# A change to a kernel

A Trainium2 kernel in Tile for eight cores. Each change is traced through the code before it is run; then its result is given, and at the end why.

## The inputs

From the reference program:

~~~python
kernel_name = 'mk_vit_tower_cls_d1_tok_img256_84b0ac'
~~~

The reference program's inputs, by name, type and shape, before any split over the cores:

~~~text
x: bfloat16 [16, 512, 512, 1]
cls_tok: bfloat16 [1, 1, 256]
L0_tok_pos_emb: bfloat16 [4096, 64]
L0_tok_dense_w: bfloat16 [256, 256]
L0_tok_dense_b: bfloat16 [256]
L0_attn_W_Q: bfloat16 [256, 256]
L0_attn_W_K: bfloat16 [256, 256]
L0_attn_W_V: bfloat16 [256, 256]
L0_ffn_router_w: bfloat16 [8, 256]
L0_ffn_w1: bfloat16 [8, 256, 256]
L0_ffn_b1: bfloat16 [8, 256]
L0_ffn_w2: bfloat16 [8, 256, 256]
L0_ffn_b2: bfloat16 [8, 256]
~~~

## The kernel

This version passes the check below.

~~~python
import numpy as np
import ml_dtypes
import concourse.bass as bass
from concourse import mybir
from concourse.replica_groups import get_cc_xor_peer_info
F32 = mybir.dt.float32
BF = mybir.dt.bfloat16
ALU = mybir.AluOpType
ACT = mybir.ActivationFunctionType
AX = mybir.AxisListType
S = 1025
D = 256
NI = 2
NE = 8
GAMMA = 0.96875
def input_shard_spec():
    return {"x": (("core_a", "core_b", "hbm"), None, None, None)}
def _tables():
    inv = 1.0 / 10000.0 ** (np.arange(0, D, 2, dtype=np.float64) / D)
    n = np.arange(S, dtype=np.float64)
    ang = n[None, :] * inv[:, None]
    gq = GAMMA ** (n - 512.0)
    gk = GAMMA ** (512.0 - n)
    c, s = np.cos(ang), np.sin(ang)
    t = np.stack([c * gq, s * gq, c * gk, s * gk], axis=1)
    return t.astype(np.float32).astype(ml_dtypes.bfloat16)
def _indicator():
    r = np.zeros((2, 256), np.float32)
    r[0, 1:] = 1.0
    r[1, 0] = 1.0
    return r.astype(ml_dtypes.bfloat16)
def kernel(tc, ins, outs):
    nc = tc.nc
    out = outs[0]
    x = ins["x"]
    bf = ml_dtypes.bfloat16
    tab_d = nc.inline_tensor(_tables(), name="ropetab")
    ident_d = nc.inline_tensor(np.eye(128, dtype=np.float32).astype(bf), name="ident")
    caus_d = nc.inline_tensor(np.triu(np.ones((128, 128), np.float32)).astype(bf), name="causal")
    ind_d = nc.inline_tensor(_indicator(), name="indic")
    land = [nc.dram_tensor(f"land{s}", [7, n, D], BF, kind="Internal")
            for s, n in enumerate((512, 512, 512, 256, 128, 128, 2))]
    with (
        tc.collective(replica_groups=[list(range(8))], shared_outs=[ld[:] for ld in land], sems=7) as cc,
        tc.sbuf_pool(name="per", bufs=1) as per,
        tc.sbuf_pool(name="wk", bufs=2) as wk,
        tc.psum_pool(name="ps", bufs=1) as pp,
    ):
        NB = {"g": 2, "mh": 2, "acc": 4}
        def ps(shape=None, dt=F32, tag="g"):
            return pp.tile(shape or [128, 512], dt, name="ps_" + tag, tag=tag, bufs=NB[tag])
        XI = [per.tile([128, 2048], BF, name=f"XI{i}") for i in range(NI)]
        PI = per.tile([128, 64, 32], BF, name="PI")
        Wd = per.tile([128, 2, D], BF, name="Wd")
        def load_x(i, eng):
            xv = x[i, :, :, 0].rearrange("(gh q r) w -> q gh (r w)", q=4, r=4)
            eng.dma_start(out=XI[i][:], in_=xv)
        def load_pos(q, eng):
            pv = ins["L0_tok_pos_emb"][:, :].rearrange("(gh eh ew) (qh r) -> eh qh gh ew r", gh=32, eh=2, qh=2)
            eng.dma_start(out=PI[32 * q:32 * q + 32], in_=pv[q // 2, q % 2])
        BC = per.tile([2, D], BF, name="BC")
        nc.gpsimd.dma_start(out=BC[0:1], in_=ins["L0_tok_dense_b"][:].unsqueeze(0))
        nc.gpsimd.dma_start(out=BC[1:2], in_=ins["cls_tok"][0])
        ind = per.tile([2, 256], BF, name="indt")
        nc.gpsimd.dma_start(out=ind[:], in_=ind_d[:, :])
        load_x(0, nc.sync)
        load_pos(0, nc.scalar)
        load_pos(1, nc.sync)
        load_pos(2, nc.scalar)
        load_pos(3, nc.sync)
        wdv = ins["L0_tok_dense_w"][:, :].rearrange("(q h w) n -> h q w n", q=4, h=2)
        for h in range(2):
            nc.gpsimd.dma_start(out=Wd[:, h], in_=wdv[h])
        ident = per.tile([128, 128], BF, name="identt")
        nc.scalar.dma_start(out=ident[:], in_=ident_d[:, :])
        Wqkv = []
        for nm in ("Q", "K", "V"):
            w = per.tile([128, 2, D], BF, name=f"W{nm}")
            nc.scalar.dma_start(out=w[:], in_=ins[f"L0_attn_W_{nm}"][:, :].rearrange("(k p) n -> p k n", p=128))
            Wqkv.append(w)
        WQ, WK, WV = Wqkv
        load_x(1, nc.sync)
        tab = per.tile([128, 4, S], BF, name="tab")
        nc.sync.dma_start(out=tab[:, :, 0:512], in_=tab_d[:, :, 0:512])
        caus = per.tile([128, 128], BF, name="caust")
        nc.gpsimd.dma_start(out=caus[:], in_=caus_d[:, :])
        RB = per.tile([16, D], BF, name="RB")
        nc.gpsimd.dma_start(out=RB[0:8], in_=ins["L0_ffn_router_w"][:, :])
        nc.gpsimd.dma_start(out=RB[8:16], in_=ins["L0_ffn_b1"][:, :])
        B2 = per.tile([NE, D], BF, name="B2")
        nc.gpsimd.dma_start(out=B2[:], in_=ins["L0_ffn_b2"][:, :])
        nc.sync.dma_start(out=tab[:, :, 512:S], in_=tab_d[:, :, 512:S])
        W1 = per.tile([128, NE, 2, D], BF, name="W1")
        W2 = per.tile([128, NE, 2, D], BF, name="W2")
        nc.sync.dma_start(out=W1[:], in_=ins["L0_ffn_w1"][:, :, :].rearrange("e (k p) n -> p e k n", p=128))
        nc.sync.dma_start(out=W2[:], in_=ins["L0_ffn_w2"][:, :, :].rearrange("e (k p) n -> p e k n", p=128))
        PT = [per.tile([128, 2, S], BF, name=f"PT{i}") for i in range(NI)]
        KT = [per.tile([128, 2, 1024], BF, name=f"KT{i}") for i in range(NI)]
        V = [per.tile([128, 8, D], BF, name=f"V{i}") for i in range(NI)]
        rwT = per.tile([128, 2, NE], BF, name="rwT")
        b1T = per.tile([128, 2, NE], F32, name="b1T")
        L = per.tile([128, NI, 9, 2], BF, name="L")
        nc.gpsimd.memset(L[:], 0.0)
        for i in range(NI):
            nc.gpsimd.memset(PT[i][:, :, 0:1], 0.0)
        nhalf = per.tile([128, 1], F32, name="nhalf")
        nc.vector.memset(nhalf[:], -0.5)
        pre = per.tile([128, 1], F32, name="pre")
        wz = per.tile([128, 512], BF, name="wz")
        nc.vector.memset(wz[:], 0.0)
        def warm(n, rhs):
            for _ in range(n):
                p = ps(tag="mh")
                nc.tensor.matmul(p[:], wz[:, 0:128], rhs, start=True, stop=True)
        def tokenize(i):
            for h in range(2):
                xv = XI[i][:, 1024 * h:1024 * h + 1024]
                x4 = xv.rearrange("p (y e c) -> p y e c", y=2, c=8)
                nc.vector.tensor_tensor(
                    x4, x4, PI[:, :, 16 * h:16 * h + 16].rearrange("p e (y c) -> p y e c", y=2), ALU.add)
                nc.vector.transpose(
                    PT[i][:, h, 1:S].rearrange("p (gh gw) -> p gw gh", gw=32),
                    xv.rearrange("p (y g w) -> p g y w", y=2, w=16))
        def ln_stats(hs, rows, tag):
            n = len(hs)
            st = wk.tile([128, n, 6], F32, name="st" + tag)
            mv = wk.tile([128, n, 2], F32, name="mv" + tag)
            rs = wk.tile([128, n], F32, name="rs" + tag)
            for a, h in enumerate(hs):
                nc.vector.bn_stats(st[:rows, a], h)
            for a in range(n):
                nc.vector.bn_aggr(mv[:rows, a], st[:rows, a])
            nb = wk.tile([128, n], F32, name="nb" + tag)
            nc.vector.tensor_scalar(rs[:rows], mv[:rows, :, 1], 1e-5, None, ALU.add)
            nc.vector.tensor_scalar(nb[:rows], mv[:rows, :, 0], -1.0, None, ALU.mult)
            nc.gpsimd.tensor_tensor(rs[:rows], rs[:rows], nhalf[:rows].to_broadcast([rows, n]), ALU.pow)
            nc.gpsimd.tensor_tensor(nb[:rows], nb[:rows], rs[:rows], ALU.mult)
            return mv, rs, nb
        def rope(q, dst, ti, tcol, n):
            C = tab[:, 2 * ti, tcol].unsqueeze(1).to_broadcast([128, 2, n])
            Sn = tab[:, 2 * ti + 1, tcol].unsqueeze(1).to_broadcast([128, 2, n])
            m1 = wk.tile([128, 2, 512], BF, name="m1")
            m2 = wk.tile([128, 2, 512], BF, name="m2")
            nc.vector.tensor_tensor(m1[:, :, :n], q, C, ALU.mult)
            nc.vector.tensor_tensor(m2[:, :, :n], q, Sn, ALU.mult)
            nc.vector.tensor_tensor(dst[:, 0], m1[:, 0, :n], m2[:, 1, :n], ALU.subtract)
            nc.vector.tensor_tensor(dst[:, 1], m1[:, 1, :n], m2[:, 0, :n], ALU.add)
        def gates(lgp, rows, n, tag):
            g = lambda nm, dt=F32, w=NE: wk.tile([128, n, w], dt, name=nm + tag)[:rows]
            lg, tp, d, e, f, z = g("lg"), g("tp"), g("gd"), g("ge"), g("gf"), g("gz", w=2)
            cw = g("cw", BF)
            nc.vector.tensor_copy(lg, lgp)
            for a in range(n):
                nc.vector.max(tp[:, a], lg[:, a])
            bc = [rows, n, NE]
            nc.vector.tensor_tensor(d, tp[:, :, 0:1].to_broadcast(bc), lg, ALU.subtract)
            nc.scalar.activation(d, d, ACT.Tanh, scale=0.5)
            nc.vector.tensor_tensor(f, lg, tp[:, :, 1:2].to_broadcast(bc), ALU.is_ge)
            nc.vector.tensor_scalar(e, d, 1.0, None, ALU.add)
            nc.vector.reciprocal(e, e)
            nc.vector.tensor_scalar(d, d, -1.0, 1.0, ALU.mult, ALU.add)
            nc.vector.tensor_tensor(e, e, d, ALU.mult)
            nc.vector.tensor_reduce(z[:, :, 0:1], e, AX.X, ALU.add)
            nc.vector.tensor_tensor(e, e, f, ALU.mult)
            nc.vector.tensor_reduce(z[:, :, 1:2], e, AX.X, ALU.add)
            nc.vector.scalar_tensor_tensor(z[:, :, 1:2], z[:, :, 0:1], 1e-12, z[:, :, 1:2], ALU.mult, ALU.max)
            nc.vector.reciprocal(z[:, :, 1:2], z[:, :, 1:2])
            nc.vector.tensor_tensor(cw, e, z[:, :, 1:2].to_broadcast(bc), ALU.mult)
            return cw
        def gate_bcast(cw, rows, n, blk, cbw, cbname):
            p = ps([NE, 512], BF)
            for a in range(n):
                nc.tensor.transpose(p[:, rows * a:rows * a + rows], cw[:, a], ident[:rows, :rows])
            w = n * rows
            ct = wk.tile([NE, cbw], BF, name="ct" + cbname)
            nc.vector.tensor_copy(ct[:, :w], p[:, :w])
            cb = wk.tile([128, NE, cbw], BF, name="cb" + cbname)
            dd = nc.dram_tensor(f"ctd{blk}", [NE, w], BF, kind="Internal")
            nc.sync.dma_start(out=dd[:, :], in_=ct[:, :w])
            nc.sync.dma_start(out=cb[:, :, :w], in_=dd[:, :].partition_broadcast(128))
            return ct, cb
        class Block:
            def __init__(self, b):
                self.b, (self.i, self.g) = b, divmod(b, 2)
            def p0(self):
                i, g = self.i, self.g
                self.H = [ps([128, 2, D], tag="acc") for _ in range(2)]
                for a in range(4):
                    j = 4 * g + a
                    o = self.H[a // 2][:, a % 2]
                    nc.tensor.matmul(o, ind[:, 128 * (j > 0):128 * (j > 0) + 128], BC[:],
                                     start=a % 2 == 0, stop=False, skip_group_check=True)
                    for k in range(2):
                        nc.tensor.matmul(o, PT[i][:, k, 128 * j:128 * j + 128], Wd[:, k],
                                         start=False, stop=k == 1, skip_group_check=True)
                self.hs = [self.H[a // 2][:, a % 2] for a in range(4)]
                self.xn = wk.tile([128, 4, D], BF, name="xn")
                self.ln = [ln_stats(self.hs[2 * h:2 * h + 2], 128, f"a{h}") for h in range(2)]
            def p0n(self):
                for h in range(2):
                    mv, rs, nb = self.ln[h]
                    for c in range(2):
                        a = 2 * h + c
                        nc.scalar.activation(self.xn[:, a], self.hs[a], ACT.Identity,
                                             bias=nb[:, c:c + 1], scale=rs[:, c:c + 1])
            def _transpose(self, src, name):
                dst = wk.tile([128, 2, 512], BF, name=name)
                for h in range(2):
                    p = ps([128, 2, 256], BF)
                    for c in range(2):
                        a = 2 * h + c
                        for k in range(2):
                            nc.tensor.transpose(p[:, k, 128 * c:128 * c + 128],
                                                src[:, a, 128 * k:128 * k + 128], ident[:])
                    nc.scalar.copy(dst[:, :, 256 * h:256 * h + 256], p[:])
                return dst
            def p1(self):
                self.X = self._transpose(self.xn, "X1T")
            def _qk(self, w, dst, ti):
                q = wk.tile([128, 2, 512], BF, name="qraw")
                for hh in range(2):
                    p = ps()
                    for k in range(2):
                        nc.tensor.matmul(p[:], w[:, k].rearrange("p (i two) -> p two i", two=2)[:, hh],
                                         self.X[:, k], start=k == 0, stop=k == 1)
                    nc.scalar.copy(q[:, hh], p[:])
                rope(q[:], dst, ti, slice(512 * self.g, 512 * self.g + 512), 512)
            def p2(self):
                self.Q = wk.tile([128, 2, 512], BF, name="QT")
                self._qk(WQ, self.Q, 0)
            def p3(self):
                self._qk(WK, KT[self.i][:, :, 512 * self.g:512 * self.g + 512], 1)
            def p4(self):
                for h in range(2):
                    p = ps([128, 2, D])
                    for a in range(2):
                        c = 128 * (2 * h + a)
                        for k in range(2):
                            nc.tensor.matmul(p[:, a], self.X[:, k, c:c + 128], WV[:, k],
                                             start=k == 0, stop=k == 1)
                    j = 4 * self.g + 2 * h
                    nc.scalar.copy(V[self.i][:, j:j + 2], p[:])
            def p5(self, part):
                g = self.g
                if part == 0:
                    self.ST = wk.tile([128, 8, 512], BF, name="ST", bufs=1)
                js = [[0, 1], [2, 3]][part] if g == 0 else [[0, 1, 2, 3], [4, 5, 6, 7]][part]
                for j in js:
                    o = max(0, 128 * (j - 4 * g))
                    p = ps()
                    for k in range(2):
                        nc.tensor.matmul(p[:, o:512], KT[self.i][:, k, 128 * j:128 * j + 128],
                                         self.Q[:, k, o:512], start=k == 0, stop=k == 1)
                    if j >= 4 * g:
                        nc.vector.tensor_tensor(self.ST[:, j, o:o + 128], p[:, o:o + 128], caus[:], ALU.mult)
                        o += 128
                    if o < 512:
                        nc.scalar.copy(self.ST[:, j, o:512], p[:, o:512])
            def p6(self):
                for a in range(4):
                    last = 4 * self.g + a
                    for j in range(last + 1):
                        nc.tensor.matmul(self.hs[a], self.ST[:, j, 128 * a:128 * a + 128], V[self.i][:, j],
                                         start=False, stop=j == last, skip_group_check=True)
                self.tn = wk.tile([128, 4, D], BF, name="tn")
                self.HT = wk.tile([128, 4, D], F32, name="HT")
                self.ln = [ln_stats(self.hs[2 * h:2 * h + 2], 128, f"b{h}") for h in range(2)]
                for h in range(2):
                    mv, rs, nb = self.ln[h]
                    for c in range(2):
                        a = 2 * h + c
                        nc.vector.tensor_scalar(self.tn[:, a], self.hs[a], mv[:, c, 0:1], rs[:, c:c + 1],
                                                ALU.subtract, ALU.mult)
            def p6h(self):
                for h in range(2):
                    mv, rs, nb = self.ln[h]
                    s1 = wk.tile([128, 2], F32, name=f"s1{h}")
                    nc.gpsimd.tensor_scalar(s1[:], rs[:], 1.0, None, ALU.add)
                    for c in range(2):
                        a = 2 * h + c
                        nc.scalar.activation(self.HT[:, a], self.hs[a], ACT.Identity,
                                             bias=nb[:, c:c + 1], scale=s1[:, c:c + 1])
            def p7(self):
                self.T2 = self._transpose(self.tn, "T2")
            def p8(self):
                p = ps([128, 4, NE])
                for a in range(4):
                    for k in range(2):
                        nc.tensor.matmul(p[:, a], self.T2[:, k, 128 * a:128 * a + 128], rwT[:, k],
                                         start=k == 0, stop=k == 1)
                self.cw = gates(p[:], 128, 4, "m")
            def p9(self):
                self.ct, self.cb = gate_bcast(self.cw, 128, 4, self.b, 512, "m")
            def g1(self, e, ts=range(4)):
                if e == 0:
                    self.hT = [None] * NE
                lo, n = 128 * ts[0], 128 * len(ts)
                self.hT[e] = hT = wk.tile([128, 2, 512], BF, name="hT", bufs=4)
                for f in range(2):
                    p = ps(tag="mh")
                    for k in range(2):
                        nc.tensor.matmul(p[:, :n], W1[:, e, k, 128 * f:128 * f + 128], self.T2[:, k, lo:lo + n],
                                         start=k == 0, stop=k == 1)
                    nc.scalar.activation(hT[:, f, :n], p[:, :n], ACT.Gelu, bias=b1T[:, f, e:e + 1])
                nc.vector.tensor_tensor(hT[:, :, :n], hT[:, :, :n],
                                        self.cb[:, e, lo:lo + n].unsqueeze(1).to_broadcast([128, 2, n]), ALU.mult)
            def g2(self, e, ts=range(4)):
                if e == 0:
                    self.Y = {}
                    for a in ts:
                        if a % 2 == 0:
                            y = ps([128, 2, D], tag="acc")
                        self.Y[a] = y[:, a % 2]
                        nc.tensor.matmul(self.Y[a], self.ct[:, 128 * a:128 * a + 128], B2[:],
                                         start=a % 2 == 0, stop=False, skip_group_check=True)
                for a in ts:
                    c = 128 * (a - ts[0])
                    for f in range(2):
                        nc.tensor.matmul(self.Y[a], self.hT[e][:, f, c:c + 128],
                                         W2[:, e, f], start=False, stop=(e == 7 and f == 1),
                                         skip_group_check=True)
            def fin(self, ts, slot):
                n = len(ts)
                og = wk.tile([128, 4, D], BF, name="og")[:, :n]
                for c, a in enumerate(ts):
                    nc.vector.tensor_tensor(og[:, c], self.HT[:, a], self.Y[a], ALU.add)
                i, s0 = self.i, 512 * self.g + 128 * ts[0]
                sl = slice(s0, s0 + 128 * n)
                nc.sync.dma_start(out=out[i, sl, :].rearrange("(a p) d -> p a d", p=128), in_=og)
                ld = land[slot]
                deliver(slot, lambda r: ld[r - 1].rearrange("(a p) d -> p a d", p=128), og, ld[:],
                        lambda: nc.gpsimd.dma_start(
                            out=out[:, sl, :].rearrange("(r two) s d -> two r (s d)", two=2)[i, 1:],
                            in_=ld[:].rearrange("r s d -> r (s d)")))
        def deliver(s, dst, src, landing, store):
            for arm in tc.SwitchCoreId([mybir.EngineType.Pool], n=128):
                r = arm.logical % 8
                if r:
                    info = get_cc_xor_peer_info(arm.logical, r, node_id_4=arm.node_id_4)
                    cc.remote_dma(dst(r), src, remote_sem=cc.sems[s], pid=info.peer_pid,
                                  routing_id=info.peer_routing_id, dma_engine_mask=info.peer_dma_mask)
                else:
                    if s == 0:
                        cc.wait_entry_barrier(synchronizes=[ld[:] for ld in land])
                    inc = sum(get_cc_xor_peer_info(arm.logical + q, q, node_id_4=arm.node_id_4)
                              .peer_dma_mask.bit_count() for q in range(1, 8))
                    cc.wait_inc(cc.sems[s], inc, acquire=[landing])
                    store()
        class Last:
            def t0(self):
                pt = per.tile([128, 2, 2], BF, name="PT16")
                for i in range(NI):
                    nc.gpsimd.tensor_copy(pt[:, :, i:i + 1], PT[i][:, :, 1024:1025])
                p = ps([2, D])
                nc.tensor.matmul(p[:], ind[:, 128:130], BC[:], start=True, stop=False)
                for k in range(2):
                    nc.tensor.matmul(p[:], pt[:, k], Wd[:, k], start=False, stop=k == 1)
                self.H = per.tile([2, D], F32, name="H16")
                nc.scalar.copy(self.H[:], p[:])
                mv, rs, _ = ln_stats([self.H[:]], 2, "c")
                self.xn = per.tile([2, D], BF, name="xn16")
                nc.vector.tensor_scalar(self.xn[:], self.H[:], mv[:2, 0, 0:1], rs[:2, 0:1], ALU.subtract, ALU.mult)
            def _transpose(self, src, name):
                p = ps([128, 2, 2], BF)
                for k in range(2):
                    nc.tensor.transpose(p[:, k], src[:, 128 * k:128 * k + 128], ident[:2, :2])
                dst = per.tile([128, 2, 2], BF, name=name)
                nc.vector.tensor_copy(dst[:], p[:])
                return dst
            def t1(self):
                self.X = self._transpose(self.xn, "X16")
            def t2(self):
                p = ps([128, 2, 2, 2])
                for ti, w in enumerate((WQ, WK)):
                    for hh in range(2):
                        for k in range(2):
                            nc.tensor.matmul(p[:, ti, hh], w[:, k].rearrange("p (i two) -> p two i", two=2)[:, hh],
                                             self.X[:, k], start=k == 0, stop=k == 1)
                qr = per.tile([128, 2, 2, 2], BF, name="qr16")
                nc.vector.tensor_copy(qr[:], p[:])
                self.Q = per.tile([128, 2, 2], BF, name="Q16")
                self.K = per.tile([128, 2, 2], BF, name="K16")
                for ti, dst in enumerate((self.Q, self.K)):
                    C = tab[:, 2 * ti, 1024:1025].unsqueeze(1).to_broadcast([128, 2, 2])
                    Sn = tab[:, 2 * ti + 1, 1024:1025].unsqueeze(1).to_broadcast([128, 2, 2])
                    m1 = per.tile([128, 2, 2], BF, name=f"m1s{ti}")
                    m2 = per.tile([128, 2, 2], BF, name=f"m2s{ti}")
                    nc.vector.tensor_tensor(m1[:], qr[:, ti], C, ALU.mult)
                    nc.vector.tensor_tensor(m2[:], qr[:, ti], Sn, ALU.mult)
                    nc.vector.tensor_tensor(dst[:, 0], m1[:, 0], m2[:, 1], ALU.subtract)
                    nc.vector.tensor_tensor(dst[:, 1], m1[:, 1], m2[:, 0], ALU.add)
                p = ps([1, 2, D])
                for i in range(NI):
                    for k in range(2):
                        nc.tensor.matmul(p[:, i], self.X[:, k, i:i + 1], WV[:, k], start=k == 0, stop=k == 1)
                self.V = per.tile([1, 2, D], BF, name="V16")
                nc.scalar.copy(self.V[:], p[:])
            def t3(self):
                p = ps([128, NI, 9])
                for i in range(NI):
                    for j in range(8):
                        for k in range(2):
                            nc.tensor.matmul(p[:, i, j:j + 1], KT[i][:, k, 128 * j:128 * j + 128],
                                             self.Q[:, k, i:i + 1], start=k == 0, stop=k == 1)
                    for k in range(2):
                        nc.tensor.matmul(p[:1, i, 8:9], self.K[:, k, i:i + 1],
                                         self.Q[:, k, i:i + 1], start=k == 0, stop=k == 1)
                for i in range(NI):
                    nc.vector.tensor_copy(L[:, i, 0:8, i], p[:, i, 0:8])
                    nc.vector.tensor_copy(L[0:1, i, 8:9, i], p[0:1, i, 8:9])
            def t4(self):
                p = ps([2, D])
                seq = [(L[:, i, j], V[i][:, j]) for i in range(NI) for j in range(8)]
                seq += [(L[0:1, i, 8], self.V[:, i]) for i in range(NI)]
                for a, (l, r) in enumerate(seq):
                    nc.tensor.matmul(p[:], l, r, start=a == 0, stop=a == len(seq) - 1)
                nc.vector.tensor_tensor(self.H[:], self.H[:], p[:], ALU.add)
                mv, rs, _ = ln_stats([self.H[:]], 2, "d")
                self.tn = per.tile([2, D], BF, name="tn16")
                nc.vector.tensor_scalar(self.tn[:], self.H[:], mv[:2, 0, 0:1], rs[:2, 0:1], ALU.subtract, ALU.mult)
                nc.gpsimd.tensor_tensor(self.H[:], self.H[:], self.tn[:], ALU.add)
            def t5(self):
                self.T2 = self._transpose(self.tn, "T16")
            def t6(self):
                p = ps([2, 1, NE])
                for k in range(2):
                    nc.tensor.matmul(p[:, 0], self.T2[:, k], rwT[:, k], start=k == 0, stop=k == 1)
                self.cw = gates(p[:], 2, 1, "s")
            def t7(self):
                self.ct, self.cb = gate_bcast(self.cw, 2, 1, 4, 2, "s")
            def t8(self):
                p = ps([128, NE, 2, 2])
                for e in range(NE):
                    for f in range(2):
                        for k in range(2):
                            nc.tensor.matmul(p[:, e, f], W1[:, e, k, 128 * f:128 * f + 128], self.T2[:, k],
                                             start=k == 0, stop=k == 1)
                h = per.tile([128, NE, 2, 2], F32, name="h16")
                self.h = per.tile([128, NE, 2, 2], BF, name="h16b")
                nc.vector.tensor_tensor(h[:], p[:], b1T[:].rearrange("p f e -> p e f").unsqueeze(3).to_broadcast([128, NE, 2, 2]),
                                        ALU.add)
                nc.scalar.activation(self.h[:], h[:], ACT.Gelu)
                nc.vector.tensor_tensor(self.h[:], self.h[:],
                                        self.cb[:].unsqueeze(2).to_broadcast([128, NE, 2, 2]), ALU.mult)
            def t9(self):
                p = ps([2, D])
                nc.tensor.matmul(p[:], self.ct[:], B2[:], start=True, stop=False)
                for e in range(NE):
                    for f in range(2):
                        nc.tensor.matmul(p[:], self.h[:, e, f], W2[:, e, f], start=False, stop=(e == 7 and f == 1))
                og = per.tile([2, D], BF, name="og16")
                nc.vector.tensor_tensor(og[:], self.H[:], p[:], ALU.add)
                nc.sync.dma_start(out=out[0:2, 1024, :], in_=og[:])
                deliver(6, lambda r: land[6][r - 1], og[:], land[6][:],
                        lambda: nc.gpsimd.dma_start(
                            out=out[:, 1024, :].rearrange("(r two) d -> r two d", two=2)[1:],
                            in_=land[6][:]))
        B = [Block(b) for b in range(4)]
        T = Last()
        head = tc.manual_schedule(engines={mybir.EngineType.PE, mybir.EngineType.DVE,
                                           mybir.EngineType.Activation, mybir.EngineType.Pool})
        with head:
            nc.scalar.activation(pre[:], nhalf[:], ACT.Gelu)
            warm(34, wz[:])
            tokenize(0)
            B[0].p0()
            B[0].p0n()
            B[1].p0()
            tokenize(1)
            warm(8, PT[0][:, 1, 0:512])
            B[0].p1()
            warm(3, B[0].xn[:, 2:4].rearrange("p a d -> p (a d)"))
            B[0].p2()
            B[0].p3()
            B[0].p4()
            warm(3, B[0].X[:, 0])
            B[1].p0n()
            B[0].p5(0)
            B[0].p5(1)
            B[1].p1()
            B[0].p6()
            warm(2, B[0].X[:, 0])
            B[1].p2()
            warm(2, B[0].X[:, 0])
            pr = ps([128, 2, 16], BF)
            for k in range(2):
                nc.tensor.transpose(pr[:, k, :], RB[:, 128 * k:128 * k + 128], ident[:16, :16])
            nc.vector.tensor_copy(rwT[:], pr[:, :, 0:8])
            nc.vector.tensor_copy(b1T[:], pr[:, :, 8:16])
            B[0].p7()
            B[0].p8()
            B[0].p6h()
            B[1].p3()
            B[1].p4()
            B[0].p9()
        def phase(b, pieces, ts=range(4)):
            for e in range(NE):
                B[b].g1(e, ts)
                if e:
                    B[b].g2(e - 1, ts)
                for f in pieces[e]:
                    f()
            B[b].g2(NE - 1, ts)
        none = [[]] * NE
        phase(0, [[lambda: B[1].p5(0)], [lambda: B[1].p5(1), T.t0], [B[1].p6, B[1].p6h], [T.t1], [B[1].p7, T.t2],
                  [B[2].p0, B[2].p0n, B[1].p8], [B[1].p9, B[2].p1], [B[2].p2, B[2].p3]])
        B[0].fin(range(4), 0)
        B[2].p4()
        phase(1, [[lambda: B[2].p5(0)], [lambda: B[2].p5(1)], [B[2].p6, B[2].p6h], [], [B[2].p7], [B[3].p0, B[3].p0n, B[2].p8],
                  [B[2].p9, B[3].p1], [B[3].p2, B[3].p3]])
        B[1].fin(range(4), 1)
        B[3].p4()
        phase(2, [[lambda: B[3].p5(0)], [lambda: B[3].p5(1)], [B[3].p6, B[3].p6h, T.t3], [T.t4], [B[3].p7, B[3].p8, T.t5],
                  [B[3].p9, T.t6], [T.t7], []])
        B[2].fin(range(4), 2)
        phase(3, [[], [T.t8], [T.t9], [], [], [], [], []], range(2))
        B[3].fin(range(2), 3)
        phase(3, none, range(2, 4))
        B[3].fin([2], 4)
        B[3].fin([3], 5)
~~~

## The check

Each version is built for the chip and then run in the instruction-level simulator with its race detector on. The run must end, and the outputs must be finite and agree with the reference within bounds. A version can fail by a data race, a semaphore race, a deadlock, NaN or inf, wrong values, a read of memory that it has not written, or a refusal by the build. The simulator fills memory that was never written with NaN and refuses most reads of bytes that still belong to an earlier tile. Tile gives a tile its slot at its first write; tiles of one tag take their slots in the order in which the code first writes them, while other ready work may be reordered; a deadlock over slots is found when the kernel is built.

## Change 1, to the kernel above

~~~diff
--- before.py
+++ after.py
@@ -13,6 +13,10 @@
 NI = 2
 NE = 8
 GAMMA = 0.96875
+CAP = 384
+OV = 1024 - CAP
+NM = NE * CAP
+NS = NE * 1024
 def input_shard_spec():
     return {"x": (("core_a", "core_b", "hbm"), None, None, None)}
 def _tables():
@@ -38,6 +42,10 @@
     ident_d = nc.inline_tensor(np.eye(128, dtype=np.float32).astype(bf), name="ident")
     caus_d = nc.inline_tensor(np.triu(np.ones((128, 128), np.float32)).astype(bf), name="causal")
     ind_d = nc.inline_tensor(_indicator(), name="indic")
+    stri_d = nc.inline_tensor(np.triu(np.ones((128, 128), np.float32), 1).astype(bf), name="stri")
+    iota_d = nc.inline_tensor(np.tile(np.arange(8, dtype=np.float32), (128, 1)), name="iota")
+    xs_d = nc.dram_tensor("xslots", [NS, D], BF, kind="Internal")
+    ys_d = nc.dram_tensor("yslots", [NS, D], BF, kind="Internal")
     land = [nc.dram_tensor(f"land{s}", [7, n, D], BF, kind="Internal")
             for s, n in enumerate((512, 512, 512, 256, 128, 128, 2))]
     with (
@@ -94,6 +102,18 @@
         W2 = per.tile([128, NE, 2, D], BF, name="W2")
         nc.sync.dma_start(out=W1[:], in_=ins["L0_ffn_w1"][:, :, :].rearrange("e (k p) n -> p e k n", p=128))
         nc.sync.dma_start(out=W2[:], in_=ins["L0_ffn_w2"][:, :, :].rearrange("e (k p) n -> p e k n", p=128))
+        stri = per.tile([128, 128], BF, name="strit")
+        nc.sync.dma_start(out=stri[:], in_=stri_d[:, :])
+        iota = per.tile([128, NE], F32, name="iotat")
+        nc.sync.dma_start(out=iota[:], in_=iota_d[:, :])
+        B2B = per.tile([128, NE, D], BF, name="B2B")
+        nc.sync.dma_start(out=B2B[:], in_=ins["L0_ffn_b2"][:, :].partition_broadcast(128))
+        ones = per.tile([128, 128], BF, name="ones")
+        nc.vector.memset(ones[:], 1.0)
+        zt = per.tile([128, D], BF, name="zt")
+        nc.vector.memset(zt[:], 0.0)
+        nc.sync.dma_start(out=xs_d[:, :].rearrange("(k p) d -> p k d", p=128),
+                          in_=zt[:].unsqueeze(1).to_broadcast([128, NS // 128, D]))
         PT = [per.tile([128, 2, S], BF, name=f"PT{i}") for i in range(NI)]
         KT = [per.tile([128, 2, 1024], BF, name=f"KT{i}") for i in range(NI)]
         V = [per.tile([128, 8, D], BF, name=f"V{i}") for i in range(NI)]
@@ -174,7 +194,7 @@
             w = n * rows
             ct = wk.tile([NE, cbw], BF, name="ct" + cbname)
             nc.vector.tensor_copy(ct[:, :w], p[:, :w])
-            cb = wk.tile([128, NE, cbw], BF, name="cb" + cbname)
+            cb = wk.tile([128, NE, cbw], BF, name="cb" + cbname, bufs=1)
             dd = nc.dram_tensor(f"ctd{blk}", [NE, w], BF, kind="Internal")
             nc.sync.dma_start(out=dd[:, :], in_=ct[:, :w])
             nc.sync.dma_start(out=cb[:, :, :w], in_=dd[:, :].partition_broadcast(128))
@@ -182,6 +202,7 @@
         class Block:
             def __init__(self, b):
                 self.b, (self.i, self.g) = b, divmod(b, 2)
+                self.rx = {}
             def p0(self):
                 i, g = self.i, self.g
                 self.H = [ps([128, 2, D], tag="acc") for _ in range(2)]
@@ -262,8 +283,8 @@
                     for j in range(last + 1):
                         nc.tensor.matmul(self.hs[a], self.ST[:, j, 128 * a:128 * a + 128], V[self.i][:, j],
                                          start=False, stop=j == last, skip_group_check=True)
-                self.tn = wk.tile([128, 4, D], BF, name="tn")
-                self.HT = wk.tile([128, 4, D], F32, name="HT")
+                self.tn = wk.tile([128, 4, D], BF, name="tn", bufs=4)
+                self.HT = wk.tile([128, 4, D], F32, name="HT", bufs=4)
                 self.ln = [ln_stats(self.hs[2 * h:2 * h + 2], 128, f"b{h}") for h in range(2)]
                 for h in range(2):
                     mv, rs, nb = self.ln[h]
@@ -288,7 +309,10 @@
                     for k in range(2):
                         nc.tensor.matmul(p[:, a], self.T2[:, k, 128 * a:128 * a + 128], rwT[:, k],
                                          start=k == 0, stop=k == 1)
-                self.cw = gates(p[:], 128, 4, "m")
+                if self.i == 1:
+                    R.route(p[:], self.g)
+                else:
+                    self.cw = gates(p[:], 128, 4, "m")
             def p9(self):
                 self.ct, self.cb = gate_bcast(self.cw, 128, 4, self.b, 512, "m")
             def g1(self, e, ts=range(4)):
@@ -321,31 +345,178 @@
                                          skip_group_check=True)
             def fin(self, ts, slot):
                 n = len(ts)
-                og = wk.tile([128, 4, D], BF, name="og")[:, :n]
+                og = wk.tile([128, 4, D], BF, name="og", bufs=3)[:, :n]
                 for c, a in enumerate(ts):
                     nc.vector.tensor_tensor(og[:, c], self.HT[:, a], self.Y[a], ALU.add)
+                self.emit(og, ts, slot)
+            def emit(self, og, ts, slot):
+                n = len(ts)
                 i, s0 = self.i, 512 * self.g + 128 * ts[0]
                 sl = slice(s0, s0 + 128 * n)
                 nc.sync.dma_start(out=out[i, sl, :].rearrange("(a p) d -> p a d", p=128), in_=og)
                 ld = land[slot]
-                deliver(slot, lambda r: ld[r - 1].rearrange("(a p) d -> p a d", p=128), og, ld[:],
-                        lambda: nc.gpsimd.dma_start(
-                            out=out[:, sl, :].rearrange("(r two) s d -> two r (s d)", two=2)[i, 1:],
-                            in_=ld[:].rearrange("r s d -> r (s d)")))
-        def deliver(s, dst, src, landing, store):
+                send(slot, lambda r: ld[r - 1].rearrange("(a p) d -> p a d", p=128), og)
+                self.rx[slot] = lambda: recv(slot, lambda: nc.gpsimd.dma_start(
+                    out=out[:, sl, :].rearrange("(r two) s d -> two r (s d)", two=2)[i, 1:],
+                    in_=ld[:].rearrange("r s d -> r (s d)")))
+        def send(s, dst, src):
             for arm in tc.SwitchCoreId([mybir.EngineType.Pool], n=128):
                 r = arm.logical % 8
                 if r:
                     info = get_cc_xor_peer_info(arm.logical, r, node_id_4=arm.node_id_4)
                     cc.remote_dma(dst(r), src, remote_sem=cc.sems[s], pid=info.peer_pid,
                                   routing_id=info.peer_routing_id, dma_engine_mask=info.peer_dma_mask)
-                else:
-                    if s == 0:
+        first = []
+        def recv(s, store):
+            for arm in tc.SwitchCoreId([mybir.EngineType.Pool], n=128):
+                if arm.logical % 8 == 0:
+                    if not first:
                         cc.wait_entry_barrier(synchronizes=[ld[:] for ld in land])
                     inc = sum(get_cc_xor_peer_info(arm.logical + q, q, node_id_4=arm.node_id_4)
                               .peer_dma_mask.bit_count() for q in range(1, 8))
-                    cc.wait_inc(cc.sems[s], inc, acquire=[landing])
+                    cc.wait_inc(cc.sems[s], inc, acquire=[land[s][:]])
                     store()
+            first.append(s)
+        class Sparse:
+            def __init__(self):
+                tl = lambda nm, sh=(8, NE), dt=F32: per.tile([128, *sh], dt, name="r_" + nm)
+                self.lg, self.tp = tl("lg"), tl("tp")
+                self.ix = tl("ix", dt=mybir.dt.uint32)
+                self.M = tl("M", dt=BF)
+                self.slot = tl("slot", (8, 2), mybir.dt.uint32)
+                self.w = tl("w", (8, 2))
+                self.yg = [None] * 8
+            def route(self, p, g):
+                sl = slice(4 * g, 4 * g + 4)
+                bc = [128, 4, NE]
+                tl = lambda nm, sh=(4, NE), dt=F32: wk.tile([128, *sh], dt, name="q_" + nm)
+                lg, tp, ix, M = self.lg[:, sl], self.tp[:, sl], self.ix[:, sl], self.M[:, sl]
+                nc.vector.tensor_copy(lg, p)
+                for t in range(4):
+                    nc.vector.max(tp[:, t], lg[:, t])
+                for t in range(4):
+                    nc.vector.max_index(ix[:, t], tp[:, t], lg[:, t])
+                idf = tl("idf", (4, 2))
+                nc.vector.tensor_copy(idf[:], ix[:, :, 0:2])
+                m = [tl("m0"), tl("m1")]
+                for c in range(2):
+                    nc.vector.tensor_tensor(m[c][:], iota[:].unsqueeze(1).to_broadcast(bc),
+                                            idf[:, :, c:c + 1].to_broadcast(bc), ALU.is_equal)
+                nc.vector.tensor_tensor(M, m[0][:], m[1][:], ALU.add)
+                pre_p = ps([128, 4, NE])
+                nc.tensor.matmul(pre_p[:], stri[:], M, start=True, stop=False, skip_group_check=True)
+                for d in range(1, 4 * g + 4):
+                    t0 = max(4 * g, d)
+                    nc.tensor.matmul(pre_p[:, t0 - 4 * g:], ones[:], self.M[:, t0 - d:4 * g + 4 - d],
+                                     start=False, stop=d == 4 * g + 3, skip_group_check=True)
+                r = tl("r", (4, 2))
+                for c in range(2):
+                    nc.vector.tensor_tensor(m[c][:], m[c][:], pre_p[:], ALU.mult)
+                    nc.vector.tensor_reduce(r[:, :, c:c + 1], m[c][:], AX.X, ALU.add)
+                t1, t2 = tl("t1", (4, 2)), tl("t2", (4, 2))
+                nc.vector.tensor_scalar(t2[:], idf[:], float(OV - CAP), float(NM - CAP), ALU.mult, ALU.add)
+                nc.vector.scalar_tensor_tensor(t1[:], idf[:], float(CAP), r[:], ALU.mult, ALU.add)
+                nc.vector.scalar_tensor_tensor(t2[:], r[:], float(CAP), t2[:], ALU.is_ge, ALU.mult)
+                nc.vector.tensor_tensor(self.slot[:, sl], t1[:], t2[:], ALU.add)
+            def weights(self, g):
+                sl = slice(4 * g, 4 * g + 4)
+                tp, w = self.tp[:, sl], self.w[:, sl]
+                tl = lambda nm, sh=(4, NE), dt=F32: wk.tile([128, *sh], dt, name="q_" + nm)
+                d, e, z = tl("d"), tl("e"), tl("z", (4, 2))
+                nc.vector.tensor_tensor(d[:], tp[:, :, 0:1].to_broadcast([128, 4, NE]), tp, ALU.subtract)
+                nc.scalar.activation(d[:], d[:], ACT.Tanh, scale=0.5)
+                nc.vector.tensor_scalar(e[:], d[:], 1.0, None, ALU.add)
+                nc.vector.reciprocal(e[:], e[:])
+                nc.vector.tensor_scalar(d[:], d[:], -1.0, 1.0, ALU.mult, ALU.add)
+                nc.vector.tensor_tensor(e[:], e[:], d[:], ALU.mult)
+                nc.vector.tensor_reduce(z[:, :, 0:1], e[:], AX.X, ALU.add)
+                nc.vector.tensor_tensor(z[:, :, 1:2], e[:, :, 0:1], e[:, :, 1:2], ALU.add)
+                nc.vector.scalar_tensor_tensor(z[:, :, 1:2], z[:, :, 0:1], 1e-12, z[:, :, 1:2], ALU.mult, ALU.max)
+                nc.vector.reciprocal(z[:, :, 1:2], z[:, :, 1:2])
+                nc.vector.tensor_tensor(w, e[:, :, 0:2], z[:, :, 1:2].to_broadcast([128, 4, 2]), ALU.mult)
+            def count(self):
+                p = ps([128, NE])
+                for t in range(8):
+                    nc.tensor.matmul(p[:], ones[:], self.M[:, t], start=t == 0, stop=t == 7)
+                f = per.tile([128, 1], F32, name="cmax")
+                nc.vector.tensor_reduce(f[:], p[:], AX.X, ALU.max)
+                self.full = per.tile([128, 1], mybir.dt.int32, name="cfull")
+                nc.vector.tensor_copy(self.full[:], f[:])
+            def scatter(self, ts):
+                for t in ts:
+                    for c in range(2):
+                        i = nc.gpsimd.indirect_dma_start(
+                            out=xs_d[:, :], out_offset=bass.IndirectOffsetOnAxis(ap=self.slot[:, t, c:c + 1], axis=0),
+                            in_=B[2 + t // 4].tn[:, t % 4], in_offset=None)
+                        i = getattr(i, "ins", i)
+                        tc.declare_no_dep(i, group="scatter", reason="distinct rows")
+                        tc.add_to_no_dep_group("scatter", i)
+            def load(self, s0, n):
+                xs = wk.tile([128, 3, D], BF, name="xs", bufs=8)
+                nc.sync.dma_start(out=xs[:, :n], in_=xs_d[s0:s0 + 128 * n, :].rearrange("(a p) d -> p a d", p=128))
+                return xs
+            def x1(self, e, xs, n):
+                p = ps([128, 2, 384], BF)
+                for c in range(n):
+                    for k in range(2):
+                        nc.tensor.transpose(p[:, k, 128 * c:128 * c + 128], xs[:, c, 128 * k:128 * k + 128], ident[:])
+                xT = wk.tile([128, 2, 384], BF, name="xT")
+                w = 128 * n
+                nc.vector.tensor_copy(xT[:, :, :w], p[:, :, :w])
+                hT = wk.tile([128, 2, 384], BF, name="hS", bufs=3)
+                for f in range(2):
+                    ph = ps(tag="mh")
+                    for k in range(2):
+                        nc.tensor.matmul(ph[:, :w], W1[:, e, k, 128 * f:128 * f + 128], xT[:, k, :w],
+                                         start=k == 0, stop=k == 1)
+                    nc.scalar.activation(hT[:, f, :w], ph[:, :w], ACT.Gelu, bias=b1T[:, f, e:e + 1])
+                return hT
+            def x2(self, e, hT, s0, n, pys=None):
+                y = wk.tile([128, 3, D], BF, name="ysb", bufs=3)
+                for c0 in range(0, n, 2):
+                    m = min(2, n - c0)
+                    py = pys[c0 // 2] if pys else ps([128, 2, D], tag="acc")
+                    for c in range(m):
+                        for f in range(2):
+                            nc.tensor.matmul(py[:, c], hT[:, f, 128 * (c0 + c):128 * (c0 + c) + 128], W2[:, e, f],
+                                             start=f == 0, stop=f == 1)
+                    nc.vector.tensor_tensor(y[:, c0:c0 + m], py[:, :m],
+                                            B2B[:, e].unsqueeze(1).to_broadcast([128, m, D]), ALU.add)
+                nc.sync.dma_start(out=ys_d[s0:s0 + 128 * n, :].rearrange("(a p) d -> p a d", p=128), in_=y[:, :n])
+            def loads(self):
+                self.xs = [self.load(CAP * e, 3) for e in range(NE)]
+                self.hT = [None] * NE
+            def step(self, e):
+                if e < NE:
+                    self.hT[e] = self.x1(e, self.xs[e], 3)
+                if e:
+                    self.x2(e - 1, self.hT[e - 1], CAP * (e - 1), 3)
+            def overflow(self):
+                v = nc.values_load(self.full[0:1, 0:1], min_val=0, max_val=1024)
+                with tc.If(v > CAP):
+                    pys = [ps([128, 2, D], tag="acc") for _ in range(2)]
+                    for e in range(NE):
+                        for c in range(0, OV // 128, 3):
+                            n = min(3, OV // 128 - c)
+                            s0 = NM + OV * e + 128 * c
+                            xs = self.load(s0, n)
+                            self.x2(e, self.x1(e, xs, n), s0, n, pys)
+            def gather(self, ts):
+                for t in ts:
+                    self.yg[t] = yg = wk.tile([128, 2, D], BF, name="yg", bufs=8)
+                    for c in range(2):
+                        nc.gpsimd.indirect_dma_start(
+                            out=yg[:, c], out_offset=None, in_=ys_d[:, :],
+                            in_offset=bass.IndirectOffsetOnAxis(ap=self.slot[:, t, c:c + 1], axis=0))
+            def combine(self, ts, slot):
+                b = B[2 + ts[0] // 4]
+                og = wk.tile([128, 4, D], BF, name="og", bufs=3)[:, :len(ts)]
+                for c, t in enumerate(ts):
+                    acc = wk.tile([128, D], F32, name="yacc")
+                    yg = self.yg[t]
+                    nc.vector.scalar_tensor_tensor(acc[:], yg[:, 0], self.w[:, t, 0:1], b.HT[:, t % 4], ALU.mult, ALU.add)
+                    nc.vector.scalar_tensor_tensor(og[:, c], yg[:, 1], self.w[:, t, 1:2], acc[:], ALU.mult, ALU.add)
+                b.emit(og, [t % 4 for t in ts], slot)
         class Last:
             def t0(self):
                 pt = per.tile([128, 2, 2], BF, name="PT16")
@@ -451,12 +622,12 @@
                 og = per.tile([2, D], BF, name="og16")
                 nc.vector.tensor_tensor(og[:], self.H[:], p[:], ALU.add)
                 nc.sync.dma_start(out=out[0:2, 1024, :], in_=og[:])
-                deliver(6, lambda r: land[6][r - 1], og[:], land[6][:],
-                        lambda: nc.gpsimd.dma_start(
-                            out=out[:, 1024, :].rearrange("(r two) d -> r two d", two=2)[1:],
-                            in_=land[6][:]))
+                send(6, lambda r: land[6][r - 1], og[:])
+                self.rx = lambda: recv(6, lambda: nc.gpsimd.dma_start(
+                    out=out[:, 1024, :].rearrange("(r two) d -> r two d", two=2)[1:], in_=land[6][:]))
         B = [Block(b) for b in range(4)]
         T = Last()
+        R = Sparse()
         head = tc.manual_schedule(engines={mybir.EngineType.PE, mybir.EngineType.DVE,
                                            mybir.EngineType.Activation, mybir.EngineType.Pool})
         with head:
@@ -465,7 +636,6 @@
             tokenize(0)
             B[0].p0()
             B[0].p0n()
-            B[1].p0()
             tokenize(1)
             warm(8, PT[0][:, 1, 0:512])
             B[0].p1()
@@ -473,14 +643,15 @@
             B[0].p2()
             B[0].p3()
             B[0].p4()
+            B[2].p0()
             warm(3, B[0].X[:, 0])
-            B[1].p0n()
+            B[2].p0n()
             B[0].p5(0)
             B[0].p5(1)
-            B[1].p1()
+            B[2].p1()
             B[0].p6()
             warm(2, B[0].X[:, 0])
-            B[1].p2()
+            B[2].p2()
             warm(2, B[0].X[:, 0])
             pr = ps([128, 2, 16], BF)
             for k in range(2):
@@ -490,31 +661,70 @@
             B[0].p7()
             B[0].p8()
             B[0].p6h()
+            B[2].p3()
+            B[2].p4()
+            B[0].p9()
+        def phase(b, pieces, es=range(NE)):
+            for e in es:
+                B[b].g1(e)
+                if e:
+                    B[b].g2(e - 1)
+                for f in pieces.get(e, []):
+                    f()
+            if es[-1] == NE - 1:
+                B[b].g2(NE - 1)
+        def X(e):
+            return lambda: R.step(e)
+        with tc.manual_schedule(engines={mybir.EngineType.Pool}):
+            phase(0, {0: [lambda: B[2].p5(0)], 1: [lambda: B[2].p5(1), T.t0], 2: [B[2].p6, B[2].p6h], 3: [T.t1],
+                      4: [B[2].p7, T.t2], 5: [B[3].p0, B[3].p0n, B[2].p8],
+                      6: [B[3].p1, lambda: R.scatter(range(4)), lambda: R.weights(0)], 7: [B[3].p2, B[3].p3]})
+            B[0].fin(range(4), 0)
+            B[1].p0()
+            B[3].p4()
+            B[1].p0n()
+            B[3].p5(0)
+            B[3].p5(1)
+            B[1].p1()
+            B[3].p6()
+            B[1].p2()
             B[1].p3()
+            B[3].p7()
+            B[3].p8()
             B[1].p4()
-            B[0].p9()
-        def phase(b, pieces, ts=range(4)):
-            for e in range(NE):
-                B[b].g1(e, ts)
-                if e:
-                    B[b].g2(e - 1, ts)
-                for f in pieces[e]:
-                    f()
-            B[b].g2(NE - 1, ts)
-        none = [[]] * NE
-        phase(0, [[lambda: B[1].p5(0)], [lambda: B[1].p5(1), T.t0], [B[1].p6, B[1].p6h], [T.t1], [B[1].p7, T.t2],
-                  [B[2].p0, B[2].p0n, B[1].p8], [B[1].p9, B[2].p1], [B[2].p2, B[2].p3]])
-        B[0].fin(range(4), 0)
-        B[2].p4()
-        phase(1, [[lambda: B[2].p5(0)], [lambda: B[2].p5(1)], [B[2].p6, B[2].p6h], [], [B[2].p7], [B[3].p0, B[3].p0n, B[2].p8],
-                  [B[2].p9, B[3].p1], [B[3].p2, B[3].p3]])
-        B[1].fin(range(4), 1)
-        B[3].p4()
-        phase(2, [[lambda: B[3].p5(0)], [lambda: B[3].p5(1)], [B[3].p6, B[3].p6h, T.t3], [T.t4], [B[3].p7, B[3].p8, T.t5],
-                  [B[3].p9, T.t6], [T.t7], []])
-        B[2].fin(range(4), 2)
-        phase(3, [[], [T.t8], [T.t9], [], [], [], [], []], range(2))
-        B[3].fin(range(2), 3)
-        phase(3, none, range(2, 4))
-        B[3].fin([2], 4)
-        B[3].fin([3], 5)
+            B[1].p5(0)
+            B[1].p5(1)
+            B[1].p6()
+            R.scatter(range(4, 8))
+            R.loads()
+            B[3].p6h()
+            B[1].p7()
+            B[1].p8()
+            B[1].p9()
+            B[1].p6h()
+            R.count()
+            R.weights(1)
+            B[0].rx[0]()
+            phase(1, {0: [T.t3], 1: [T.t4], 2: [T.t5], 3: [T.t6, X(0)], 4: [X(1), X(2), T.t7]}, range(5))
+            phase(1, {5: [X(3), X(4)], 6: [X(5), X(6)]}, range(5, 7))
+            R.step(7)
+            R.step(8)
+            R.overflow()
+            R.gather(range(4))
+            phase(1, {7: []}, [7])
+            T.t8()
+            T.t9()
+            B[1].fin(range(4), 1)
+            R.gather(range(4, 6))
+            R.combine([0, 1, 2, 3], 2)
+            R.gather([6])
+            R.combine([4, 5], 3)
+            R.gather([7])
+            R.combine([6], 4)
+            R.combine([7], 5)
+            B[1].rx[1]()
+            T.rx()
+            B[2].rx[2]()
+            B[3].rx[3]()
+            B[3].rx[4]()
+            B[3].rx[5]()
~~~

### Trace

1. The diff in order.
 - Constants: CAP 384, OV 640, NM 3072, NS 8192.
 - DRAM: `xslots` and `yslots`, each [8192, 256] BF; inline `stri` and `iota`.
 - SBUF `per`: `stri`, `iota`, `B2B`, `ones`, `zt`; one DMA zeroes `xs_d`.
 - Tags: `cb` goes to bufs 1, `tn` and `HT` to 4, `og` to 3.
 - `p8` routes blocks 2 and 3 through `R.route`.
 - `deliver` splits into `send` and `recv`; `fin` into `fin` and `emit`.
 - `Sparse` is new: route, weights, count, scatter, load, x1, x2, overflow, gather, combine.
 - The order becomes blocks 0, 2, 3, 1; the tail is under a manual schedule of Pool.

2. Space. Old `per` tiles come to about 69,300 bytes per partition (XI 8192, tab 8200, W1 and W2 16384, PT 8200, KT and V 16384, the rest about 11,900). New ones add 5152, the `r_` tiles 1024, Last's about 4200: near 80,000. In `wk`: m1/m2 8192, xn, X1T, qraw, QT and T2 4096 each, ST 8192, tn 8192, HT 16384, cb 8192, hT 8192, og 6144, xs 12288, xT 3072, hS 4608, ysb 4608, yg 8192, yacc 2048, ct 2048 and about 5300 of small tiles: near 126,000. The total is about 206,000 against about 208 KiB. It fits with over 6 KiB. PSUM keeps 2+2+4 banks, and [128,2,384] BF is 1536 bytes, within one bank.

3. Does the prefix count come out right? `pre_p` starts with `stri[:]` against M, and triu with k=1 gives row m the sum over k<m. For g=0, d=1 writes `pre_p[:, 1:]` from M[0:3]; d=3 writes column 3 from M[0:1]. For g=1, d=1 takes t0=4: all four from M[3:7]; d=4: M[0:4]; d=7: column 3 from M[0:1], with stop. Widths agree on each trip. Only the first matmul has start and it covers all 32 columns, so the later ones add, by the rule the Trainium skill's PSUM page gives. M of block 2 is written before block 3's route.

4. Slots. t1 = 384·e + r; t2 = 256·e + 2688 when r ≥ 384. For e=0, r=384 the sum is 3072 = NM; for e=7, r=1023 it is 1792+2688+2688+1023 = 8191, the last row. For r=383, e=7: 3071. No two choices share a row, and none is out of bounds. Values stay exact in fp32.

5. Operands. `max_index` gets uint32 [128,8] outputs and SBUF inputs; `m[c] * pre_p` has one PSUM input. Pool takes no PSUM operand: `scatter` reads `tn`, `gather` writes `yg`. `B2B` and `iota` are loaded by DMA before use.

6. Do the scatters lose an ordering? Sixteen indirect writes name all of `xs_d`; `declare_no_dep` and `add_to_no_dep_group` remove edges only between members of "scatter". The zeroing DMA is not in the group, so each scatter still follows it, and `load` reads are not in it either, so they follow the scatters if the tracker keeps every writer. The Trainium skill's DMA page says nothing orders two DMAs without a semaphore; step 4 shows the rows distinct, so none is needed among them. How the tracker stores grouped writers is not in the printed lines. That stays the largest open point.

7. Are unwritten rows read? `xs_d` is wholly zeroed, so loads of 384 rows read zeros or tokens. `ys_d` rows below 3072 are written by x2 for e=0..7, via step(1)..step(8). Rows from 3072 are written only in `tc.If(v > CAP)`; a token indexes them only if its r ≥ 384, so some count exceeds 384, and `count` takes the maximum over experts. The overflow loop does c=0 with 3, c=3 with 2 chunks: 640 rows. Closed on both branches.

8. Slots of acc (4 banks). B0.H takes 2, B2.H 2; Y0 needs B0.H back, which p6h of the head reads last. B3.p0 in piece 5 needs B2.H, read last by p6h in piece 2. B1.p0 follows fin 0, freeing Y0. Y1 needs B3.H: `B[3].p6h()` is before phase 1. x2's tiles, from piece 4, need B1.H, freed by `B[1].p6h()`. Y1 holds 2 through the If, so `pys` gets the other 2. No cycle.

9. Other tags. ST (1): B0.p6, B2.p6, B3.p6 each precede the next block's p5. T2 (2): B0 holds one through phase 0; B2's ends at p8; B3 and B1 follow. cb (1): B1.p9 comes after phase 0. rs/nb of "b": B3 and B1 overlap, 2 slots. HT and tn: four blocks, four slots. xs: eight loads, eight slots, all consumed by step(7) before the overflow. yg: eight tiles, eight slots. og: the fourth needs B0's, sent long before.

10. Pool order. Scatter 0..3 follows B2.p8; scatter 4..8 follows B3.p8; gathers follow the If. `recv(0)` waits on core 0 only, for sends that the other cores issue before their own recv. No later Pool instruction feeds an earlier one.

11. Semaphores. Each slot keeps its own `cc.sems[s]` and the same `inc`. `first` is empty during the whole of `recv(0)`, so the entry barrier stands there once, and later receives follow on Pool. All seven receives are called: 0, 1, 6, 2, 3, 4, 5.

12. Values. Phase keeps g2 order: es 0–4, 5–6, then 7 with the final g2(7). `x2` has closed groups per column half, so the second start clears only bits, not the first half's data. w0·(y+b2)+w1·(y+b2)+HT equals the dense sum, since the other gates were zero. Blocks 2 and 3 supply K and V of image 1, and B0 and B1 of image 0, before t3.

13. Weighing. No certain fault appears. The riskiest access is the load of `xs_d` after grouped scatters; the line that closes it is `tc.add_to_no_dep_group("scatter", i)`, which exempts only scatter against scatter. The conditional with tiles allocated inside and the open column of `pre_p`, covered by `skip_group_check=True`, are smaller risks. The forecast is a pass.

Verdict before the run: it passes the check (chance of passing: 64 in 100).

### Result

The version passed the check.

## Why change 1 passed

A near version deadlocked:

~~~text
concourse.bass_interp.DeadlockException: Deadlock detected!
Tile ps_acc_2252 (needed by I-2230, BassTileConditionalBlock from kernel.py::496) is waiting for a slot of tag 'acc' of pool 'ps' (bufs=4); only 2 of that tag's slots are held (by ps_acc_1802, ps_acc_1805), but this control-flow block can't start until as many are free as its body uses.
If the tiles on a line above must be live at the same time, raise bufs= for their tag or give some of them another tag.
Core 0, ins I-2697, InstRegisterMove from kernel.py::507 deadlocked waiting for instruction I-2230, BassTileConditionalBlock from kernel.py::496 to start in instruction I-2697
[cut]
~~~

From that version to this one:

~~~diff
--- before.py
+++ after.py
@@ -472,9 +472,9 @@
                     nc.scalar.activation(hT[:, f, :w], ph[:, :w], ACT.Gelu, bias=b1T[:, f, e:e + 1])
                 return hT
-            def x2(self, e, hT, s0, n):
+            def x2(self, e, hT, s0, n, pys=None):
                 y = wk.tile([128, 3, D], BF, name="ysb", bufs=3)
                 for c0 in range(0, n, 2):
                     m = min(2, n - c0)
-                    py = ps([128, 2, D], tag="acc")
+                    py = pys[c0 // 2] if pys else ps([128, 2, D], tag="acc")
                     for c in range(m):
                         for f in range(2):
@@ -495,4 +495,5 @@
                 v = nc.values_load(self.full[0:1, 0:1], min_val=0, max_val=1024)
                 with tc.If(v > CAP):
+                    pys = [ps([128, 2, D], tag="acc") for _ in range(2)]
                     for e in range(NE):
                         for c in range(0, OV // 128, 3):
@@ -500,5 +501,5 @@
                             s0 = NM + OV * e + 128 * c
                             xs = self.load(s0, n)
-                            self.x2(e, self.x1(e, xs, n), s0, n)
+                            self.x2(e, self.x1(e, xs, n), s0, n, pys)
             def gather(self, ts):
                 for t in ts:
~~~

The easiest place to break is the slot count of tag `acc` (bufs 4) at `with tc.If(v > CAP):`. The rule comes from the message: this control-flow block cannot start until as many of that tag's slots are free as its body uses.

Block 1's `self.Y` takes two `acc` tiles at e = 0. They stay open across `R.overflow()`, because `phase(1, {7: []}, [7])` and `B[1].fin(range(4), 1)` come after it. Two slots are then left, and the last readers of the two Y tiles stand after the If in the code.

In the near version `x2` took `py = ps([128, 2, D], tag="acc")` on each trip. The chunks of 3 and 2 give three tiles per expert, 24 over eight experts, so the body asks for more than two slots. The message says that two slots are held, by ps_acc_1802 and ps_acc_1805, likely the two Y tiles, and that I-2230 never starts.

This version takes `pys = [ps([128, 2, D], tag="acc") for _ in range(2)]` once inside the If. Then `py = pys[c0 // 2] if pys` uses index 0 or 1, and the call passes `pys`. The body uses two tiles: 2 + 2 = 4.

Tile's ordinary dependencies order each reuse of those banks. The calls from `step` still take fresh tiles, outside the If. The near version gives no program, so nothing of it reaches a chip.

The trace in hindsight. The forecast was right. Step 8 decided it: "Y1 holds 2 through the If, so `pys` gets the other 2"; recounted, 2 + 2 = 4 slots. It does not state the message's rule that the whole body's slots must be free before the block starts. Step 13 then ranks "The conditional with tiles allocated inside" below the loads of `xs_d`, although the near version broke there.

Step 10 is false in "scatter 4..8": `R.scatter(range(4, 8))` covers 4 to 7. Its conclusion stands.

The pass settles, for the simulator, step 6's doubt about loads after grouped scatters. Steps 6 and 13 leaned there on unprinted tracker behaviour. The space sum of step 2 recounts to about 206,000 bytes.

To carry over. When a Tile conditional takes tiles of a tag while tiles opened before it stay live past it, count the slots its whole body uses against those left free, and check that no release it needs comes only after the block.
